# A change to a kernel

A Trainium2 kernel in raw Bass. Each change is traced through the code before it is run; then its result is given, and at the end why.

## The inputs

From the reference program:

~~~python
kernel_name = 'mk_perceiver_d4_seqx_r8_7ef273'
~~~

The reference program's inputs, by name, type and shape:

~~~text
x: float32 [64, 32, 128]
ctx_1024: float32 [64, 257, 128]
L0_xattn_W1: float32 [128, 128]
L0_xattn_b1: float32 [128]
L0_xattn_W2: float32 [128, 128]
L0_xattn_b2: float32 [128]
L0_xattn_gamma: float32 [128]
L0_xattn_beta: float32 [128]
L0_attn_A_log: float32 [128, 16]
L0_attn_D_param: float32 [128]
L0_attn_W_delta: float32 [128, 128]
L0_attn_b_delta: float32 [128]
L0_attn_W_B: float32 [128, 16]
L0_attn_W_C: float32 [128, 16]
L0_attn_W_router: float32 [128, 4]
L0_attn_Wg: float32 [4, 128, 256]
L0_attn_Wu: float32 [4, 128, 256]
L0_attn_Wd: float32 [4, 256, 128]
L0_attn_wn_exp: float32 [4, 256]
L0_attn_norm_w: float32 [128]
L0_ffn_router_w: float32 [128, 4]
L0_ffn_router_b: float32 [4]
L0_ffn_wq: float32 [4, 128, 128]
L0_ffn_bq: float32 [4, 128]
L0_ffn_wk: float32 [4, 128, 128]
L0_ffn_bk: float32 [4, 128]
L0_ffn_wv: float32 [4, 128, 128]
L0_ffn_bv: float32 [4, 128]
L0_ffn_wo: float32 [4, 128, 128]
L0_ffn_bo: float32 [4, 128]
L1_xattn_edge_index: int32 [2, 16]
L1_xattn_Wq: float32 [128, 128]
L1_xattn_bq: float32 [128]
L1_xattn_Wk: float32 [128, 128]
L1_xattn_bk: float32 [128]
L1_xattn_Wv: float32 [128, 128]
L1_xattn_bv: float32 [128]
L1_attn_w_q: float32 [128, 128]
L1_attn_w_k: float32 [128, 128]
L1_attn_w_v: float32 [128, 128]
L1_attn_w_o: float32 [128, 128]
L1_ffn_w12: float32 [8, 256, 128]
L1_ffn_w3: float32 [8, 128, 128]
L1_ffn_shared_w1: float32 [512, 128]
L1_ffn_shared_w2: float32 [512, 128]
L1_ffn_shared_w3: float32 [128, 512]
L1_ffn_router_w: float32 [8, 128]
L1_ffn_expert_bias: float32 [8]
L2_xattn_hW: float32 [128, 128]
L2_xattn_hb: float32 [128]
L2_xattn_cW: float32 [128, 128]
L2_xattn_cb: float32 [128]
L2_xattn_qW: float32 [128, 128]
L2_xattn_qb: float32 [128]
L2_xattn_kW: float32 [128, 128]
L2_xattn_kb: float32 [128]
L2_xattn_vW: float32 [128, 128]
L2_xattn_vb: float32 [128]
L2_xattn_oW: float32 [128, 128]
L2_xattn_ob: float32 [128]
L2_attn_wq: float32 [128, 128]
L2_attn_bq: float32 [128]
L2_attn_wk: float32 [128, 128]
L2_attn_bk: float32 [128]
L2_attn_wv: float32 [128, 128]
L2_attn_bv: float32 [128]
L2_attn_wo: float32 [128, 128]
L2_attn_bo: float32 [128]
L2_ffn_gate_w: float32 [16, 128]
L2_ffn_w1: float32 [16, 128, 512]
L2_ffn_w2: float32 [16, 512, 128]
L3_xattn_ln1_g: float32 [128]
L3_xattn_ln1_b: float32 [128]
L3_xattn_ln2_g: float32 [128]
L3_xattn_ln2_b: float32 [128]
L3_xattn_Wq: float32 [128, 1024]
L3_xattn_Wkv: float32 [128, 2048]
L3_xattn_Wo: float32 [1024, 128]
L3_attn_w_qkvw: float32 [128, 512]
L3_attn_w_out: float32 [128, 128]
L3_ffn_ln1_g: float32 [128]
L3_ffn_ln1_b: float32 [128]
L3_ffn_ln2_g: float32 [128]
L3_ffn_ln2_b: float32 [128]
L3_ffn_Wq: float32 [128, 128]
L3_ffn_Wk: float32 [128, 128]
L3_ffn_Wv: float32 [128, 128]
L3_ffn_Wo: float32 [128, 128]
L3_ffn_Wg: float32 [128, 8]
L3_ffn_W1: float32 [8, 128, 512]
L3_ffn_b1: float32 [8, 512]
L3_ffn_W2: float32 [8, 512, 128]
L3_ffn_b2: float32 [8, 128]
~~~

## The kernel

This version passes the check below. Parts that the changes do not touch are left out, as marked.

~~~python
from contextlib import ExitStack
import numpy as np
import concourse.bass as bass
from concourse import mybir
F32 = mybir.dt.float32
BF16 = mybir.dt.bfloat16
I32 = mybir.dt.int32
ALU = mybir.AluOpType
ACT = mybir.ActivationFunctionType
AXX = mybir.AxisListType.X
P = 128
NB, S, D = 64, 32, 128
# ... lines 13 to 17 left out
U = 257
# ... lines 19 to 21 left out
NG = H // HG
# ... lines 23 to 38 left out
KIND = {"outsq": "square", "ffn_relu": "relu", "gelu": "relu", "expA": "soft", "soft_exp": "exp", "high": "parts",
# ... lines 40 to 44 left out
        "mean": "ms", "totals": "ms", "zero": "cleared", "ones_row": "cleared", "second_dve": "second",
# ... lines 46 to 73 left out
    def due(self, *events):
        out = {}
        for event in events:
            if event is None:
                continue
            name, key = event
            if any(isinstance(k, int) and k < 0 for k in (key if isinstance(key, tuple) else (key,))):
                continue
            sem, value = ("any", 1) if self.tally.dry else self.tally.at[event]
            if value > max(self.seen.get(sem, 0), out.get(sem, 0)):
                out[sem] = value
        if self.tally.dry:
            return []
        self.seen.update(out)
        return [(self.tally.sem(sem), value) for sem, value in out.items()]
class Region:
    def __init__(self, arena, lo, hi):
        self.arena, self.lo, self.at, self.hi = arena, lo, lo, hi
# ... lines 92 to 148 left out
        self.arena = arena = stack.enter_context(nc.sbuf_tensor("arena", [P, ARENA], F32))
        self.PS = stack.enter_context(nc.psum_tensor("PS", [P, 8, 512], F32))
        keep = Region(arena, 0, 7200)
        self.X, self.XN = keep.take(NT, D), keep.take(NT, D)
# ... lines 153 to 175 left out
def norm_stats_dve(e, T, tag, q, src, eps, small, ready=None, twice=False, by_act=False, key=None):
# ... lines 177 to 204 left out
def norm_apply_dve(e, T, tag, q, dst, src, small, gamma=None, beta=None, twice=False, key=None):
# ... lines 206 to 228 left out
def norm_dve(e, T, tag, dst, src, eps, small, ready=None, gamma=None, beta=None, twice=False):
# ... lines 230 to 241 left out
def norm_pool(e, T, g, tag, small, twice=False, qs=range(NQ)):
# ... lines 243 to 246 left out
    norm_pool(e, T, g, tag, small, qs=(q,))
# ... lines 248 to 272 left out
def cols_pe(e, T, g, tag, src, free, banks, ready=None, warm=(0, 0, 0, 0), qs=range(NQ)):
# ... lines 274 to 291 left out
def cols_act(e, T, g, tag, dst, banks, by_position=False, qs=range(0, NQ, 2)):
# ... lines 293 to 297 left out
def cols_dve(e, T, g, tag, dst, banks, by_position=False, qs=range(1, NQ, 2)):
# ... lines 299 to 303 left out
def lin_pe(e, T, g, tag, w_, src, free, banks, ready, qs=range(NQ)):
# ... lines 305 to 311 left out
def lin_act(e, T, g, tag, dst, banks, bias=None, qs=range(0, NQ, 2)):
# ... lines 313 to 321 left out
def lin_dve(e, T, g, tag, dst, banks, bias=None, qs=range(1, NQ, 2)):
# ... lines 323 to 406 left out
def rows_to_x_dve(e, T, g, tag, b, q, bias=None, tmp=None):
# ... lines 408 to 428 left out
        norm_pool(e, T, self.g, self.n, self.g.small, qs=(q,))
    def start_dve(self, e, T, by_position=False):
# ... lines 431 to 437 left out
    def start_pe(self, e, T, free, fill=None):
# ... lines 439 to 443 left out
        cols_pe(e, T, g, self.n, g.XN, free, range(4), warm=warm, qs=range(NQ - 1))
        if fill is not None:
            fill()
        cols_pe(e, T, g, self.n, g.XN, free, range(4), warm=warm, qs=(NQ - 1,))
    def start_act(self, e, T, by_position=False):
# ... lines 449 to 458 left out
class CrossAttention:
# ... lines 460 to 500 left out
    def pe(self, e, T, free, ready, more, steps, idle, first=None):
# ... lines 502 to 566 left out
    def act(self, e, T, more, steps, first=None):
# ... lines 568 to 599 left out
    def dve(self, e, T, more, steps):
        tag, PS = self.tag, self.g.PS
        def maxima(i):
            st = self.st[i % 4]
            for w in T.due(("x_scores", (tag, i)), ("x_out", (tag, i - 4))):
                e.wait_ge(*w)
            e.tensor_reduce(st[:, 0:1], PS[:, i % 3, 0:U], AXX, ALU.max).then_inc(*T.step())
            for w in T.due(T.prev()):
                e.wait_ge(*w)
            if self.shift is None:
                e.tensor_scalar(st[:, 1:2], st[:, 0:1], -self.scale, None, ALU.mult).then_inc(*T.done("x_negmax", (tag, i)))
                return
            shift = self.shift[:, i:i + 1]
            e.scalar_tensor_tensor(out=st[:, 4:5], in0=st[:, 0:1], scalar=self.scale, in1=shift, op0=ALU.mult,
                                   op1=ALU.add).then_inc(*T.step())
            for w in T.due(T.prev()):
                e.wait_ge(*w)
            e.tensor_tensor(st[:, 1:2], shift, st[:, 4:5], ALU.subtract).then_inc(*T.done("x_negmax", (tag, i)))
# ... lines 618 to 630 left out
        maxima(0)
        for i in range(steps):
            if i + 1 < NT:
                maxima(i + 1)
# ... lines 635 to 690 left out
        cols_act(e, T, g, 0, g.XT, self.COLS, qs=(0,))
# ... lines 692 to 774 left out
class L0Attn(Layer):
# ... lines 776 to 778 left out
    def __init__(self, g):
# ... lines 780 to 785 left out
        self.rest = [room.take(QW) for _ in range(2)]
# ... lines 787 to 818 left out
    def pe(self, e, T):
# ... lines 820 to 841 left out
        def hidden(n, f):
# ... lines 843 to 845 left out
            for b, what, name, after in two[::-1] if f else two:
                for w in T.due(free[b], ("a0_y", q)):
                    e.wait_ge(*w)
                e.matmul(PS[:, b, :], W[what][:, at:at + P], self.yT[:, cut(q)], start=True, stop=True).then_inc(*T.done(name, (n, f)))
# ... lines 850 to 912 left out
    def act(self, e, T):
# ... lines 914 to 919 left out
        def prepare(q, k):
            c, r = cut(q), self.rest[q % 2]
# ... lines 922 to 1039 left out
    def dve(self, e, T):
# ... lines 1041 to 1045 left out
        def prepare(q, k):
            c, r = cut(q), self.rest[q % 2]
# ... lines 1048 to 1202 left out
class HeadStream:
    BANK, WIDE = 5, S + HG
    def __init__(self, g, tag, room, parts, xT, scale, OT, block=None, softcap=None):
# ... lines 1206 to 1213 left out
        self.rest = [room.take(H) for _ in range(2)]
# ... lines 1215 to 1286 left out
    def dve(self, e, T, more):
# ... lines 1288 to 1298 left out
        def divide(m):
            rest, both = self.rest[m % 2], PS[:, 7, 0:NG * self.WIDE].rearrange("p (n w) -> p n w", n=NG)
            for w in T.due(("h_average", (tag, m))):
                e.wait_ge(*w)
            e.reciprocal(rest.rearrange("p (n h) -> p n h", n=NG), both[:, :, S:]).then_inc(*T.step())
            for w in T.due(T.prev(), ("h_back", (tag, m - 2))):
                e.wait_ge(*w)
            e.tensor_tensor(self.mean[m % 2].rearrange("p (n h d) -> p n h d", n=NG, h=HG),
                            both[:, :, 0:S].rearrange("p n (h d) -> p n h d", h=HG),
                            spread(rest.rearrange("p (n h) -> p n h", n=NG), [P, NG, HG, HD], 3),
# ... lines 1309 to 1362 left out
    def pool(self, e, T, more, first=None, then=None):
# ... lines 1364 to 2072 left out
        before = None
# ... lines 2074 to 2138 left out
        before = None
# ... lines 2140 to 2274 left out
        self.before = [room.take(NT, E), room.take(NT, E)]
# ... lines 2276 to 2349 left out
        self.after.free = free
# ... lines 2351 to 2413 left out
        before, other = self.before
# ... lines 2415 to 2469 left out
class L3Cross(Layer):
# ... lines 2471 to 2514 left out
    def own(self, what, count=1):
        at = {"eps": 8, "minus": 9, "mixed": 16}[what]
# ... lines 2517 to 2968 left out
class L3Attn(Layer):
# ... lines 2970 to 2973 left out
    PASSES_AT = {0: (("first", 0), ("second", 0)), 1: (("sums", 0), ("first", 1)), 2: (("second", 1), ("sums", 1)),
# ... lines 2975 to 2979 left out
    MAXIMA_AT, TOTAL_AT, MIX_AT = {2: 0, 3: 1, 5: 2, 11: 3}, {5: 0, 7: 1, 10: 2, 14: 3}, {8: 0, 9: 1, 12: 2, 16: 3}
# ... lines 2981 to 3037 left out
    def passes_at(self, n):
        for q in range(self.LAST):
            for what, u in self.PASSES_AT.get(n - 16 * q - self.START, ()):
                yield what, self.NU * q + u
    def rest(self, table):
# ... lines 3043 to 3046 left out
    def store(self, e, T, q, half=None):
# ... lines 3048 to 3056 left out
            for r in range(2):
                at = 2 * BG * c + BG * r
                e.dma_start(t["mixed"][c][BG * q:BG * q + BG].rearrange("b (h r f) -> r b h f", h=NP, r=2)[r][:, :, lo:hi],
                            self.o[at:at + BG, :, lo:hi]).then_inc(*T.done(f"m3_back{q}", (half, "out", c, r), 16))
    def fetch(self, e, T, q, half=None):
        for w in T.due((f"m3_back{q}", (half, "out", 3, 1))):
            e.wait_ge(*w)
        for c in range(4):
            e.dma_start(self.back[q][:, c, :], self.g.t["mixed"][c][self.BG * q:self.BG * q + self.BG].rearrange(
                "b (i d) -> (b i) d", d=D)).then_inc(*T.done(f"m3_back{q}", c, 16))
    def sp(self, e, T):
        self.store(e, T, 2)
        self.fetch(e, T, 2)
        for half in range(self.NE):
            self.store(e, T, self.LAST, half)
        self.fetch(e, T, self.LAST, self.NE - 1)
    def turn_pe(self, e, T, free, t, b):
        g = self.g
        for w in T.due(free[b], ("m3_xn", t)):
            e.wait_ge(*w)
        e.transpose(g.PS[:, b, 0:P], g.XN[:, t % 2, :], g.C["ident"]).then_inc(*T.done("m3_xturned", t))
        free[b] = ("m3_xT", t)
    def features_pe(self, e, T, free, q, k, b):
        g, w_ = self.g, self.g.W["a3_w"]
        for w in T.due(free[b], ("m3_xT", 4 * q + 3)):
            e.wait_ge(*w)
        for j in range(4):
            h = 4 * k + j
            for c in range(4):
                m = e.matmul(g.PS[S * c:S * c + S, b, P * j:P * j + P], self.xT[q % 2][:, S * h:S * h + S], w_[:, P * c:P * c + P],
                             start=True, stop=True)
        m.then_inc(*T.done("m3_z_out", (q, k)))
    def step_pe(self, e, T, free, n):
        for q, k, b in self.blocks_at(n):
            self.features_pe(e, T, free, q, k, b)
            free[b] = ("m3_z_act", (q, k))
        t = self.normed_at(n)
        if t is not None:
            self.turn_pe(e, T, free, t, 5)
    def pe(self, e, T):
        g, W, PS, NP, free = self.g, self.g.W, self.g.PS, self.NP, dict.fromkeys(range(8))
        fence_before(e, T, self.n)
        free[self.around.OWN] = ("norm_var", ("m3", NT - 1))
        def turn_back(q, b):
            for w in T.due(free[b], (f"m3_back{q}", 3)):
                e.wait_ge(*w)
            for c in range(4):
                m = e.transpose(PS[:, b, P * c:P * c + P], self.back[q][:, c, :], g.C["ident"])
            m.then_inc(*T.done("m3_back_turned", q))
            free[b] = ("m3_yT", q)
        def output(q, b):
            for w in T.due(free[b], ("m3_yT", q)):
                e.wait_ge(*w)
            for c in range(4):
                m = e.matmul(PS[:, b, P * c:P * c + P], self.yT[q][:, P * c:P * c + P], W["a3_wo"], start=True, stop=True)
            m.then_inc(*T.done("m3_rows", q))
            free[b] = ("m3_added", q)
        def add_products(u):
            for n, b in enumerate(range(4 * u, 4 * u + 4)):
                for w in T.due(free[b], ("m3_first", ("end", u)), ("m3_second_dve", ("end", u))):
                    e.wait_ge(*w)
                e.matmul(PS[:, b, :], g.C["ident"], self.pa[u][:, 2 * n:2 * n + 2, :], start=True, stop=False)
                m = e.matmul(PS[:, b, :], g.C["ident"], self.pb[u][:, 2 * n:2 * n + 2, :], start=False, stop=True)
            m.then_inc(*T.done("m3_scores", u))
        def subtract(u):
            w_ = 2 * NP
            for n, b in enumerate(range(4 * u, 4 * u + 4)):
                x = spread(self.least_end[:, u, w_ * n:w_ * n + w_], [P, w_, NP], 2)
                for w in T.due(("m3_least", ("end", u))):
                    e.wait_ge(*w)
                m = e.matmul(PS[:, b, :].rearrange("p (r g) -> p r g", g=NP), g.C["ident"], x, start=False, stop=True,
                             skip_group_check=True)
                free[b] = ("m3_mixed", ("end", u))
            m.then_inc(*T.done("m3_less", u))
        for q in range(2):
            turn_back(q, q)
        self.turn_pe(e, T, free, NT - 1, 2)
        for k in range(4):
            self.features_pe(e, T, free, self.LAST, k, 4 + k)
            free[4 + k] = ("m3_z_dve" if k % 2 else "m3_z_act"), (self.LAST, k)
        for q in range(2):
            output(q, q)
        add_products(0)
        subtract(0)
        add_products(1)
        subtract(1)
        for q in range(2, NQ):
            turn_back(q, q - 2)
            output(q, q - 2)
    def norm_act(self, e, T, n):
        t = self.normed_at(n)
        if t is not None:
            self.apply_act(e, T, t)
    def apply_act(self, e, T, t):
        g = self.g
        for w in T.due(("norm_shift", ("m3", t)), ("m3_xturned", t - 2), ("x3_stored", ("lat", 0))):
            e.wait_ge(*w)
        e.activation(g.XN[:, t % 2, :], g.X[:, t, :], ACT.Identity, scale=g.small[:, t, 7:8],
                     bias=g.small[:, t, 1:2]).then_inc(*T.done("m3_xn", t))
    def turned_act(self, e, T, t, b):
        q, i = divmod(t, 4)
        nb = self.BG // 4
        for w in T.due(("m3_xturned", t), ("m3_z_out", (q - 2, 3)), ("x3_stored", ("lat", 1)), ("x3_stored", ("lat", 2))):
            e.wait_ge(*w)
        o = self.xT[q % 2].rearrange("p (h r b) -> p b h r", b=self.BG, r=2)[:, nb * i:nb * i + nb]
        e.copy(o, self.g.PS[:, b, 0:P].rearrange("p (b h r) -> p b h r", b=nb, r=2)).then_inc(*T.done("m3_xT", t))
    def features_act(self, e, T, q, k, b):
        for w in T.due(("m3_z_out", (q, k)), ("m3_mixed", self.NU * (q - 2) + self.NU - 1)):
            e.wait_ge(*w)
        e.copy(self.z[q % 2][:, 4 * k:4 * k + 4, :], four(self.g.PS[:, b, :])).then_inc(*T.done("m3_z_act", (q, k)))
    def exp_act(self, e, T, U):
        for w in T.due(("m3_less_pool", U)):
            e.wait_ge(*w)
        e.activation(self.a(U), self.a(U), ACT.Exp, scale=float(2 ** -0.5)).then_inc(*T.done("m3_exp", U))
    def step_act(self, e, T, n):
        for U in self.unit_at(n, self.EXP_AT):
            self.exp_act(e, T, U)
        for q, k, b in self.blocks_at(n):
            self.features_act(e, T, q, k, b)
        t = self.normed_at(n)
        if t is not None:
            self.turned_act(e, T, t, 5)
    def act(self, e, T):
        g, PS = self.g, self.g.PS
        fence_before(e, T, self.n)
        def turned_back(q, b):
            for w in T.due(("m3_back_turned", q)):
                e.wait_ge(*w)
            e.copy(self.yT[q], PS[:, b, :]).then_inc(*T.done("m3_yT", q))
        for q in range(2):
            turned_back(q, q)
        self.apply_act(e, T, NT - 1)
        self.turned_act(e, T, NT - 1, 2)
        for k in (0, 2):
            self.features_act(e, T, self.LAST, k, 4 + k)
        for u in self.rest(self.EXP_AT):
            self.exp_act(e, T, self.unit(u))
        for u in range(self.NE):
            banks = PS[:, 4 * u:4 * u + 4, :]
            for w in T.due(("m3_less", u)):
                e.wait_ge(*w)
            e.activation(self.ex[u].rearrange("p j g -> p (j g)").rearrange("p (b n) -> p b n", b=4), banks, ACT.Exp,
                         scale=float(2 ** -0.5)).then_inc(*T.done("m3_exp", ("end", u)))
            e.activation(banks, banks, ACT.Exp, scale=float(2 ** -0.5)).then_inc(*T.done("m3_exp_again", u))
        for q in range(2, NQ):
            turned_back(q, q - 2)
    def pass_pool(self, e, T, what, U):
        NU = self.NU
        q = U // NU
        features = [("m3_z_act", (q, k)) for k in range(4)]
        a, b = self.a(U), self.b(U)
        a4, b4 = self.by_four(a), self.by_four(b)
        if what == "first":
            for w in T.due(*features, ("m3_mixed", U - 3)):
                e.wait_ge(*w)
            e.tensor_tensor(a4, spread(self.of(U, 0, 0), self.wide, 3), spread(self.of(U, 1, 0), self.wide, 2),
                            ALU.mult).then_inc(*T.done("m3_first", U))
        if what == "second":
            for w in T.due(*features, ("m3_mixed", U - 3)):
                e.wait_ge(*w)
            e.tensor_tensor(b4, spread(self.of(U, 0, 1), self.wide, 3), spread(self.of(U, 1, 1), self.wide, 2),
                            ALU.mult).then_inc(*T.done("m3_second_pool", U))
        if what == "sums":
            for w in T.due(("m3_first", U), ("m3_second_pool", U)):
                e.wait_ge(*w)
            e.tensor_tensor(a, a, b, ALU.add).then_inc(*T.done("m3_sums", U))
        if what == "less":
            x = self.least[:, U % NU, :].rearrange("p (j h) -> p j h", h=self.NP)
            for w in T.due(("m3_least", U), ("m3_sums", U)):
                e.wait_ge(*w)
            e.tensor_tensor(a4, a4, spread(x, self.wide, 3), ALU.subtract).then_inc(*T.done("m3_less_pool", U))
        if what == "weigh":
            for w in T.due(("m3_exp", U), ("m3_sums", U)):
                e.wait_ge(*w)
            e.tensor_tensor(b4, a4, spread(self.of(U, 2, 1), self.wide, 2), ALU.mult).then_inc(*T.done("m3_weighed", (U, 0)))
        if what == "weigh_more":
            for w in T.due(("m3_total", U), ("m3_weighed", (U, 0))):
                e.wait_ge(*w)
            e.tensor_tensor(a4, a4, spread(self.of(U, 2, 0), self.wide, 2), ALU.mult).then_inc(*T.done("m3_weighed", (U, 1)))
    def root_pool(self, e, T, t):
        g = self.g
        root_pool(e, T, g, g.small[:, t, 7:8], ("m3", t), ("norm_var", ("m3", t)))
        for w in T.due(("norm_root", ("m3", t))):
            e.wait_ge(*w)
        e.tensor_tensor(g.small[:, t, 1:2], g.small[:, t, 0:1], g.small[:, t, 7:8], ALU.mult).then_inc(*T.done("norm_shift", ("m3", t)))
    def step_pool(self, e, T, n):
        for what, U in self.passes_at(n):
            self.pass_pool(e, T, what, U)
        t = self.stats_at(n)
        if t is not None:
            self.root_pool(e, T, t)
    def pool(self, e, T):
        fence_before(e, T, self.n)
        features = [("m3_z_act", (self.LAST, 2)), ("m3_z_dve", (self.LAST, 3))]
        rest = [(what, self.unit(u)) for several in self.rest(self.PASSES_AT) for what, u in several]
        def products(u):
            for w in T.due(*features):
                e.wait_ge(*w)
            e.tensor_tensor(self.pa[u].rearrange("p j (h g) -> p j h g", g=self.NP), spread(self.at_end(u, 0, 0), self.wide_end, 3),
                            spread(self.at_end(u, 1, 0), self.wide_end, 2), ALU.mult).then_inc(*T.done("m3_first", ("end", u)))
        def weighed(u):
            for w in T.due(("m3_exp", ("end", u))):
                e.wait_ge(*w)
# ... lines 3260 to 3270 stand in the diff
        for q in range(self.LAST):
            self.after.begin_pool(e, T, q)
    def stats_dve(self, e, T, t):
        s, own = self.g.small[:, t, :], self.around.own
        for w in T.due(("k3_added", t)):
            e.wait_ge(*w)
        e.bn_stats(s[:, 0:6], self.g.X[:, t, :]).then_inc(*T.step())
        for w in T.due(T.prev()):
            e.wait_ge(*w)
        e.bn_aggr(s[:, 6:8], s[:, 0:6]).then_inc(*T.step())
        for w in T.due(T.prev()):
            e.wait_ge(*w)
        e.tensor_tensor(s[:, 0:1], own("minus"), s[:, 6:7], ALU.mult).then_inc(*T.step())
        e.tensor_tensor(s[:, 7:8], own("eps"), s[:, 7:8], ALU.add).then_inc(*T.done("norm_var", ("m3", t)))
    def maxima_dve(self, e, T, U):
        for w in T.due(("m3_sums", U), ("m3_less_pool", U - self.NU)):
            e.wait_ge(*w)
        e.tensor_reduce(self.least[:, U % self.NU, :], self.a(U).rearrange("p (r g) -> p r g", g=self.NP), AXX,
                        ALU.max).then_inc(*T.done("m3_least", U))
    def total_dve(self, e, T, U):
        total = self.total[:, U % self.NU, :]
        for w in T.due(("m3_exp", U)):
            e.wait_ge(*w)
        e.tensor_reduce(total, self.a(U).rearrange("p (r g) -> p r g", g=self.NP), AXX, ALU.add).then_inc(*T.done("m3_total", U))
    def mix_dve(self, e, T, U, sums):
        q, u = divmod(U, self.NU)
        n = self.JU * self.NP
        total, mixed = self.total[:, u, :], sums.rearrange("p (e r) -> p e r", e=2)
        e.reciprocal(total, total).then_inc(*T.step())
        for w in T.due(("m3_weighed", (U, 1)), ("m3_mixed", U - 1)):
            e.wait_ge(*w)
        e.tensor_reduce(sums, self.ab[U % 3].rearrange("p e (r g) -> p (e r) g", g=self.NP), AXX, ALU.add).then_inc(*T.step())
        for w in T.due(T.prev()):
            e.wait_ge(*w)
        e.tensor_tensor(mixed, mixed, spread(total, [P, 2, n], 1), ALU.mult).then_inc(*T.step())
        for w in T.due(T.prev(), (f"m3_back{q - 1}", (None, "out", 3, 1)) if q else None):
            e.wait_ge(*w)
        dst = self.o.rearrange("p h (j e) -> p e j h", e=2)[:, :, self.JU * u:self.JU * u + self.JU, :]
        for f in range(2):
            m = e.tensor_tensor(dst[:, f], mixed[:, f].rearrange("p (j h) -> p j h", h=self.NP), self.of(U, 3, f), ALU.mult)
        m.then_inc(*T.done("m3_mixed", U))
    def step_dve(self, e, T, n):
        for U in self.unit_at(n, self.MIX_AT):
            self.mix_dve(e, T, U, self.around.own("mixed", P))
        for U in self.unit_at(n, self.TOTAL_AT):
            self.total_dve(e, T, U)
        for U in self.unit_at(n, self.MAXIMA_AT):
            self.maxima_dve(e, T, U)
        t = self.stats_at(n)
        if t is not None:
            self.stats_dve(e, T, t)
    def dve(self, e, T):
        g, PS, NP, JE = self.g, self.g.PS, self.NP, self.JE
        fence_before(e, T, self.n)
        features = [("m3_z_act", (self.LAST, 2)), ("m3_z_dve", (self.LAST, 3))]
        def features_out(k):
            for w in T.due(("m3_z_out", (self.LAST, k)), ("m3_mixed", self.NU * (self.LAST - 2) + self.NU - 1)):
                e.wait_ge(*w)
            e.tensor_copy(self.z[self.LAST % 2][:, 4 * k:4 * k + 4, :], four(PS[:, 4 + k, :])).then_inc(*T.done("m3_z_dve", (self.LAST, k)))
        def products(u):
            for w in T.due(*features):
                e.wait_ge(*w)
            e.tensor_tensor(self.pb[u].rearrange("p j (h g) -> p j h g", g=NP), spread(self.at_end(u, 0, 1), self.wide_end, 3),
                            spread(self.at_end(u, 1, 1), self.wide_end, 2), ALU.mult).then_inc(*T.done("m3_second_dve", ("end", u)))
        def maxima(u):
            rows = PS[:, 4 * u:4 * u + 4, :].rearrange("p b (r g) -> p (b r) g", g=NP)
            for w in T.due(("m3_scores", u)):
                e.wait_ge(*w)
            e.tensor_reduce(self.least_end[:, u], rows, AXX, ALU.max, negate=True).then_inc(*T.done("m3_least", ("end", u)))
        def weigh(u):
            total = self.total_end[:, u]
            for w in T.due(("m3_exp", ("end", u))):
                e.wait_ge(*w)
            e.tensor_reduce(total, self.ex[u].rearrange("p j (h g) -> p (j h) g", h=NP), AXX, ALU.add).then_inc(*T.step())
            for w in T.due(T.prev()):
                e.wait_ge(*w)
            e.reciprocal(total, total).then_inc(*T.step())
            for w in T.due(("m3_exp_again", u)):
                e.wait_ge(*w)
            scores = PS[:, 4 * u:4 * u + 4, :].rearrange("p b (j h g) -> p (b j) h g", h=NP, g=NP)
            e.tensor_tensor(self.by_four(self.vp[u][:, 1, :]), scores, spread(self.at_end(u, 2, 1), self.wide_end, 2),
                            ALU.mult).then_inc(*T.step())
        def mix(u):
            total, mixed = self.total_end[:, u], PS[:, 4 * u, 0:2 * JE * NP]
            for w in T.due(("m3_weighed", ("end", u)), T.prev()):
                e.wait_ge(*w)
            e.tensor_reduce(mixed, self.vp[u].rearrange("p e (r g) -> p (e r) g", g=NP), AXX, ALU.add).then_inc(*T.step())
            mixed = mixed.rearrange("p (e r) -> p e r", e=2)
            for w in T.due(T.prev()):
                e.wait_ge(*w)
            e.tensor_tensor(mixed, mixed, spread(total, [P, 2, JE * NP], 1), ALU.mult).then_inc(*T.step())
            for w in T.due(T.prev(), (f"m3_back{self.LAST - 1}", (None, "out", 3, 1))):
                e.wait_ge(*w)
            dst = self.o.rearrange("p h (j e) -> p e j h", e=2)[:, :, JE * u:JE * u + JE, :]
            for f in range(2):
                m = e.tensor_tensor(dst[:, f], mixed[:, f].rearrange("p (j h) -> p j h", h=NP), self.at_end(u, 3, f), ALU.mult)
            m.then_inc(*T.done("m3_mixed", ("end", u)))
        def residual(q, b):
            x = self.rows_of(q)
            for w in T.due(("m3_rows", q)):
                e.wait_ge(*w)
            e.tensor_tensor(x, four(PS[:, b, :]), x, ALU.add).then_inc(*T.done("m3_added", q))
            for w in T.due(("m3_added", q)):
                e.wait_ge(*w)
            self.after.begin_dve(e, T, q)
        self.stats_dve(e, T, NT - 1)
        mixes, totals, maximas = ([self.unit(u) for u in self.rest(x)] for x in (self.MIX_AT, self.TOTAL_AT, self.MAXIMA_AT))
        self.total_dve(e, T, totals[0])
        self.maxima_dve(e, T, maximas[0])
        features_out(1)
# ... lines 3381 to 3393 stand in the diff
        mix(1)
        residual(2, 0)
        for q in range(NQ - 1):
            self.after.begin_rows_dve(e, T, q)
        residual(3, 1)
class L3Ffn(Layer):
    n, ends, E, F, K = 11, 12, 8, 512, 2
    ROW = D + 2
    TILES = (2 * NTOK - E) // P + E
    WIDTH = F + 4 * D + 4
    RING, SLOTS, LEAD = 8, 12, 5
    EARLY = NT * (D + 8)
    BANKS = (5, 5, 5), (5, 5, 5), (5, 5, 2), (3, 7, 3)
    def __init__(self, g):
        self.g = g
        E, W = self.E, g.W
        early = Region(g.arena, ARENA - self.EARLY, ARENA)
        self.small, self.hr = early.take(NT, 8), early.take(NT, D)
        room = Region(g.arena, g.MID_LO, ARENA - self.EARLY)
        self.qT, self.kT, self.OT = room.take(NTOK), room.take(NTOK), room.take(NTOK)
        self.heads = HeadStream(g, 11, room, [(self.qT, self.kT, lambda q: [lin("f3_q", q)], lambda q: [lin("f3_k", q)], W["f3_Wv"], None)],
                                g.XT, float(1.0 / np.sqrt(np.float32(HD))), self.OT)
        self.fill = room.take(NT, self.ROW)
        self.rows = [room.take(NT, self.ROW) for _ in range(2)]
        self.logits, self.probs = room.take(NT, E), room.take(NT, E)
        self.sel, self.key = [room.take(NT, E) for _ in range(2)], room.take(4, E)
        self.both = room.take(NT * E // 2).bitcast(BF16).rearrange("p (t e) -> p t e", e=E)
        self.run, self.runh = room.take(NT + 1, E), room.take(NT * E // 2).bitcast(BF16).rearrange("p (t e) -> p t e", e=E)
        self.upto, self.ones = room.take(P // 2).bitcast(BF16), room.take(P // 2).bitcast(BF16)
        self.top, self.first, self.place = [room.take(4) for _ in range(2)], room.take(4), room.take(4, E)
        self.ex, self.den, self.slotf = room.take(NT), room.take(4), room.take(4)
        self.slot = [room.take(NT).bitcast(I32) for _ in range(2)]
        self.count, self.tiles, self.end, self.skip = (room.take(1, parts=E) for _ in range(4))
        self.full, self.past = room.take(NT, parts=E), room.take(self.TILES, parts=E)
        self.listf, self.list = room.take(self.TILES, parts=1), room.take(self.TILES, parts=1).bitcast(I32)
        self.w = [room.take(self.WIDTH) for _ in range(self.RING)]
        self.x = [room.take(self.ROW) for _ in range(self.SLOTS)]
        self.xT, self.hT, self.y = [room.take(P) for _ in range(2)], [room.take(4, P) for _ in range(3)], [room.take(D) for _ in range(4)]
        self.wT = room.take(NTOK, parts=E)
        self.back = [ap.rearrange("p (t d) -> p t d", d=D) for ap in (self.qT, self.kT)]
    def begin_dve(self, e, T, q):
        norm_stats_dve(e, T, "f3_h", 0, self.g.X[:, q::NQ, :], 1e-5, self.small[:, q::NQ, :], twice=True, key=q)
    def begin_pool(self, e, T, q):
        root_pool(e, T, self.g, self.small[:, q::NQ, 0:2], ("f3_h", q), ("norm_var", ("f3_h", q)))
    def begin_rows_dve(self, e, T, q):
        W = self.g.W
        norm_apply_dve(e, T, "f3_h", 0, self.hr[:, q::NQ, :], self.g.X[:, q::NQ, :], self.small[:, q::NQ, :], W["f3_g1"], W["f3_b1"],
                       twice=True, key=q)
    def once(self, e, T, quarters):
        for q in quarters:
            for t in range(4 * q, 4 * q + 4):
                i = e.tensor_scalar(self.g.XN[:, t, :], self.g.X[:, t, :], self.small[:, t, 6:7], self.small[:, t, 0:1],
                                    ALU.subtract, ALU.mult)
            i.then_inc(*T.done("normed", (11, q)))
    def half(self, e, T):
        fence_before(e, T, self.n + 1)
    def since(self, m, n):
        x = self.heads.done(m - n)
        return x[1] if x is not None and x[1] < NQ - 1 else None
    def normed(self, q):
        return "normed", ("f3_m", q)
    def loaded(self, k):
        return f"f3_tile{k % self.SLOTS}", k
    def weighed(self, k):
        return f"f3_weights{k % self.RING}", k
    def sp(self, e, T):
        g, t, E = self.g, self.g.t, self.E
        lists = t["lists"].rearrange("(a p) w -> a p w", p=P)
        fence_before(e, T, self.n)
        for w in T.due(("f3_zero", 0)):
            e.wait_ge(*w)
        for x in range(E):
            e.dma_start(t["lists"][NTOK * x:NTOK * x + NTOK, :].rearrange("(p a) w -> p a w", p=P),
                        self.fill).then_inc(*T.done("f3_slots_in", x, 16))
        e.dma_start(lists[NT * E], self.fill[:, 0, :]).then_inc(*T.done("f3_slots_in", E, 16))
        def weights(k):
            for w in T.due(("f3_down", k - self.RING)):
                e.wait_ge(*w)
            at = e.value_load(self.list[0:1, k:k + 1], min_val=0, max_val=NT * E)
            x = g.nc.s_assert_within(at >> 4, 0, E)
# ... lines 3474 to 3539 left out
        for name, out, left, right, before in (("count", g.PS[0:E, 4, 0:1], self.run[:, NT, :], C["ones"][:, 0:1], ("f3_counts", NQ - 1)),
                                               ("end", g.PS[0:E, 4, 0:1], C["upto"][0:E, 0:E], self.tiles, ("f3_tiles", 0)),
                                               ("list", g.PS[0:1, 4, 0:self.TILES], self.skip, self.past, ("f3_past", 0))):
# ... lines 3543 to 4014 left out
~~~

## The check

Each version is built for the chip and then run in the instruction-level simulator with its race detector on. The run must end, and the outputs must be finite and agree with the reference within bounds. A version can fail by a data race, a semaphore race, a deadlock, NaN or inf, wrong values, a read of memory that it has not written, or a refusal by the build. The simulator fills memory that was never written with NaN and refuses most reads of bytes that still belong to an earlier tile. The race detector takes semaphore waits and drains, with what follows from them, as order. Queue order serves between TensorE's matmuls and transposes, except in the row-tile case below; on another engine it does not order a compute instruction's write after an earlier compute instruction's read, whatever the distance. It also counts as data races, when nothing orders them, two engines on one PSUM bank and 32-partition quadrant, reads included; two matmuls from different row tiles of one tiling mode into one bank and quadrant; and two Pool instructions in which different Q7 cores both read or both write the same 16 partitions, the cores being counted from each operand's start partition. A wait on an engine's compute instruction covers its earlier compute instructions. Most reads of SBUF or PSUM bytes last written under another tensor's name are refused, padding included.

## Change 1, to the kernel above

~~~diff
--- before.py
+++ after.py
@@ -3260,11 +3260,11 @@
             e.tensor_tensor(self.by_four(self.vp[u][:, 0, :]), self.ex[u].rearrange("p j (h g) -> p j h g", g=self.NP),
                             spread(self.at_end(u, 2, 0), self.wide_end, 2), ALU.mult).then_inc(*T.done("m3_weighed", ("end", u)))
         self.root_pool(e, T, NT - 1)
-        for what, U in rest[:-2]:
+        for what, U in rest[:2]:
             self.pass_pool(e, T, what, U)
         products(0)
         products(1)
-        for what, U in rest[-2:]:
+        for what, U in rest[2:]:
             self.pass_pool(e, T, what, U)
         weighed(0)
         weighed(1)
@@ -3381,13 +3381,13 @@
         features_out(3)
         products(0)
         products(1)
-        self.total_dve(e, T, totals[1])
         for q in range(2):
             residual(q, q)
         self.mix_dve(e, T, mixes[0], self.mixed)
         maxima(0)
+        self.total_dve(e, T, totals[1])
+        maxima(1)
         self.mix_dve(e, T, mixes[1], self.mixed)
-        maxima(1)
         weigh(0)
         weigh(1)
         mix(0)
~~~

### Trace

1. Hunks, in order.
- Pool, `rest[:-2]` to `rest[:2]`: fewer passes run on `self.ab` before `products(0)` and `products(1)` write `self.pa`.
- Pool, `rest[-2:]` to `rest[2:]`: the passes from index 2 on come after the products. The two slices still cover the list once, in order.
- DVE: `self.total_dve(e, T, totals[1])` moves from before the residuals to after `maxima(0)`. `maxima(1)`, reading PSUM banks 4 to 7, moves ahead of the second `mix_dve`.

2. Which units are these? `LAST` is 3 and `NU` is 4, so q = 2 gives units 8 to 11. DVE indexes `totals[0]`, `totals[1]`, `maximas[0]`, `mixes[0]`, `mixes[1]`. With `TOTAL_AT` keys 10 and 14, `MAXIMA_AT` key 11 and `MIX_AT` keys 12 and 16, the tails fit units 10 and 11 for totals and mixes, and unit 11 for the maximum. The buffers are `ab[1]` and `ab[2]`.

3. Can Pool's products now block something DVE needs first? Products wait `("m3_z_dve", (LAST, 3))`. DVE reaches `features_out(3)` after `total_dve(10)`, which waits `m3_exp` 10, and `maxima_dve(11)`, which waits `m3_sums` 11. Therefore less 10 and sums 11 must lie in the steps or in `rest[:2]`; otherwise there is a cycle. The full `PASSES_AT` is left out. The printed spacing (sums 0 at 1 and maximum at 2; sums 1 at 2 and maximum at 3) suggests sums 11 at key 10 for the maximum at 11, hence at the head of the tail. This is plausible but not proved.

4. Does less 11 after the products starve anything earlier? `exp_act(11)` waits `m3_less_pool` 11, and DVE's `total_dve(11)` waits that exp. In the old place, total 11 stood before the residuals; now it stands after `maxima(0)`. Pool's less 11 needs only `m3_least` 11 and `m3_sums` 11. ACT performs `features_act` for k = 0 and 2 before its tail exps, so `m3_z_act` does not depend on less 11. That path closes.

5. DVE, first to last: residual 0 and 1 wait `m3_rows`; PE gives these from `output(q, q)` before `add_products(0)`. `mix_dve(10)` waits `m3_weighed (10, 1)`, whose Pool pass waits total 10, already issued. `maxima(0)` waits `m3_scores` 0, made from both engines' products. Then total 11 releases Pool's `weigh_more` 11. Does Pool reach weigh_more 10 before weigh_more 11? Mix 10 at key 12 and total 11 at key 14 put them in that order.

6. `maxima(1)` before `mix_dve(11)`: PE order is add 0, subtract 0, add 1, subtract 1. Subtract 0 waits `("m3_least", ("end", 0))` from `maxima(0)`, already behind DVE. Add 1 then needs the unit 1 products, issued before Pool's long waits. Scores 1 do not need mix 11, so no cycle appears.

7. PSUM. Could ACT meet DVE in a bank? ACT's `exp` of end unit 0 uses banks 0 to 3 after `m3_less` 0, while `maxima(1)` reads banks 4 to 7. ACT's `exp` of end unit 1 enters 4 to 7 only after `m3_less` 1, itself after `m3_least` of end unit 1. `weigh(u)` waits `m3_exp_again`. Closed.

8. SBUF for the earlier products: might `pa` overlay a buffer used by the moved passes? Before the change nothing orders mix 10 against Pool's products, and mix 11 comes after both, so in a passing kernel `ab[1]` and `ab[2]` must already be disjoint from `pa` and `pb`. Overlap with unit 9 is behind DVE's completed `m3_mixed` 9, covered by the later `m3_z_dve`.

9. Earlier `maxima(1)` also releases ACT's write of `ex[1]` and Pool's write of `vp[1]` before `mix_dve(11)` reads `ab[2]`. Formerly the DVE sequence put mix 11 first. If either overlays `ab[2]` or `self.mixed`, this becomes a race. The allocations are left out; nothing printed shows an overlay. `ex[0]` and `vp[0]` could already be written beside mix 11.

10. In-place values: `weigh_more` writes `a(11)` only after `("m3_total", U)`, so the late total reads exponentials. `mix_dve(11)` starts `reciprocal(total, total)` after that same total; the Trainium skill says a same-engine read-after-write needs a wait. The wait on `m3_weighed (11, 1)` comes only after the reciprocal, but Pool's event implies nothing for it.

11. Correcting step 10: between total 11 and the reciprocal stands `maxima(1)`. Its wait on `m3_scores` 1 follows PE's subtract 0, not total 11. Formerly `maxima(0)` and all of mix 10 intervened. The same skill section finds one intervening DVE operation removes the stale read. As for the detector, mix 10's own reciprocal likewise follows `total_dve(10)` with intervening operations, and `stats_dve` writes `s[:, 7:8]` in place after an operation that is not waited on. `maxima(1)` intervenes, so the dependence stays of the same kind.

12. Weighing: the wait graph closes if the tail begins with sums 11, and relocating total 11 matches the delayed less 11. The riskiest new access is ACT's and Pool's early use of end-unit 1 buffers; disjoint storage would close it, though it is unseen. A pass is forecast, with a possible race second and a cycle third.

Verdict before the run: it passes the check (chance of passing: 72 in 100).

### Result

The version failed with a data race.

~~~text
RaceCondition: Single-core race (core 0)
READ(arena) without proper synchronization with prior op WRITE(arena) which is DVE instruction #3106, but this READ is only synchronized with DVE instructions through #3105.
Prior Instruction I-20263 : DVE TensorReduce wait:S[s_act_exp]>=419 out=[dt.float32@arena_set+20968:[[53200, 128], [1, 64]]] in=[dt.float32@arena_set+44305:[[53200, 128], [16, 64], [1, 16]]] op=AluOpType.add axis=AxisListType.X  update:S[s_dve_least]++1
Current Instruction I-20266 : DVE Reciprocal out=[dt.float32@arena_set+20968:[[53200, 128], [1, 64]]] in=[dt.float32@arena_set+20968:[[53200, 128], [1, 64]]]  update:S[s_dve_dve_step]++1
~~~

## Trying a fix

Step 10 found it; step 11 wrongly accepts an intervening operation as order. I-20263 is `total_dve` of the last unit, DVE #3106; I-20266 is `mix_dve`'s reciprocal, synchronized only through #3105. Moving `maxima(1)` ahead exposed it. `mix_dve` must wait for its own total.

~~~diff
--- before.py
+++ after.py
@@ -3297,4 +3297,6 @@
         n = self.JU * self.NP
         total, mixed = self.total[:, u, :], sums.rearrange("p (e r) -> p e r", e=2)
+        for w in T.due(("m3_total", U)):
+            e.wait_ge(*w)
         e.reciprocal(total, total).then_inc(*T.step())
         for w in T.due(("m3_weighed", (U, 1)), ("m3_mixed", U - 1)):
~~~

The wait counts the increment on the reduction itself, so the reciprocal is ordered after #3106, and every other unit gets the same guard. The total always stands earlier in DVE's queue, so no cycle arises, and no storage is added. The remaining risk is a hidden second race: `ex[1]` may now be written while the second mix still reads its buffer, if the left-out allocations overlay them. A pass remains the more likely outcome. Chance of passing: 84 in 100.

The patched version passed the check.

The run confirms that waiting on `("m3_total", U)` clears the race, though not on a chip. The patch cures it and keeps all of the change's order.

"Moving `maxima(1)` ahead exposed it" is false: the moved `total_dve` did, since with `maxima(1)` left in place nothing would stand between total and reciprocal. "Every other unit" means those of `mix_dve`; the end units take their reciprocal in `weigh`, which already waits for `T.prev()` after its reduction.

## Why change 1 failed

The deciding rule is the checker's, from its description and message: queue order on DVE does not order a write before a later read; a wait or drain must.

Before the change, total 11 preceded the residuals. Their wait on `("m3_added", q)`, and the `T.prev()` waits inside mix 10, covered it, because a wait on an engine's compute instruction covers its earlier compute instructions.

After it, total 11 stands behind all of those. The wait of `maxima(1)` on `("m3_scores", u)` leads back through `subtract(0)` to `maxima(0)` only, which is one instruction before the total. The move of `total_dve` is therefore the line that took the cover away.

On the chip, the Trainium skill's Vector page reports stale same-engine reads, but also that one intervening DVE operation removes them, and `maxima(1)` intervenes. Those measurements were of other pairs of instructions, so they suggest that the failing version would read the right total but do not prove it; no version was run on a chip.

The trace in hindsight. Step 11 went wrong. Step 10 had found the exact pair, but step 11 dismissed it: "`maxima(1)` intervenes, so the dependence stays of the same kind." It applied a chip measurement where the check takes only waits and drains as order. Step 11 even noted that the wait on `m3_scores` 1 follows subtract 0 and not total 11, which is the fault.

Its comparison with mix 10 is false. Total 10 is followed by residuals with `T.due(("m3_added", q))`, a real wait on a later DVE instruction.

Its `stats_dve` example is no precedent either. The read of `s[:, 7:8]` follows `T.due(T.prev())` on `bn_aggr`, and the unwaited operation between writes only `s[:, 0:1]`.

Listing each DVE wait between total 11 and the reciprocal, before and after the move, would have shown the last cover vanish. The possible overlay race of step 9 and the cycle of step 3 did not appear: the patched version keeps that DVE and Pool order and passes.

To carry over. When a write, a later read of the same bytes or a wait between them is moved in the queue of any engine but TensorE, find the wait or drain that now covers the write before that read. An intervening operation, or one whose wait reaches back only to an instruction before the write, is no order to this checker.
